# A change to a kernel

A Trainium2 kernel in raw Bass. Each change is traced through the code before it is run; then its result is given, and at the end why.

## The inputs

From the reference program:

~~~python
kernel_name = 'mk_gnn_preln_d4_gnn_r32_3cae65'
~~~

The reference program's inputs, by name, type and shape:

~~~text
x: float32 [3125, 128]
src: int32 [50000]
dst: int32 [50000]
edge_attr_64: float32 [50000, 64]
edge_weight: float32 [50000]
L0_gnn_fc_w: float32 [128, 128]
L0_gnn_fc_b: float32 [128]
L0_gnn_conv_w: float32 [2, 128, 128]
L0_gnn_conv_b: float32 [2, 128]
L0_gnn_bn_gamma: float32 [3, 128]
L0_gnn_bn_beta: float32 [3, 128]
L1_gnn_W_node: float32 [128, 128]
L1_gnn_W_edge: float32 [128, 64]
L1_gnn_a: float32 [4, 96]
L2_gnn_Wq: float32 [128, 128]
L2_gnn_bq: float32 [128]
L2_gnn_Wk: float32 [128, 128]
L2_gnn_bk: float32 [128]
L2_gnn_Wv: float32 [128, 128]
L2_gnn_bv: float32 [128]
L2_gnn_Wo: float32 [128, 128]
L2_gnn_bo: float32 [128]
L3_gnn_Wt: float32 [2, 128, 128]
L3_gnn_bt: float32 [2, 128]
L3_gnn_Wg: float32 [2, 128]
L3_gnn_bg: float32 [2]
~~~

## The kernel

This version passes the check below. Parts that the changes do not touch are left out, as marked.

~~~python
import concourse.bass as bass
from concourse import mybir
from contextlib import ExitStack
F32 = mybir.dt.float32
BF16 = mybir.dt.bfloat16
I32 = mybir.dt.int32
U32 = mybir.dt.uint32
ALU = mybir.AluOpType
ACT = mybir.ActivationFunctionType
AX = mybir.AxisListType.X
P = 128
D = 128
N = 3125
E = 50000
NB = (N + P - 1) // P
NP = NB * P
TAIL = N - (NB - 1) * P
LANES = 125
# ... lines 19 to 22 left out
TILES = (E // P + NB + 15) // 16 * 16
# ... lines 24 to 30 left out
REC = 8
R_SRC, R_DST, R_W, R_E = 0, 1, 2, 4
# ... lines 33 to 35 left out
EPS = 1e-5
# ... lines 37 to 89 left out
def there(g, before=GROUPS):
    return not isinstance(g, int) or 0 <= g < before
def gnn_kernel(nc, x, src, dst, edge_attr, edge_weight, fc_w, fc_b, conv_w, conv_b, bn_gamma, bn_beta,
               W_node, W_edge, a_vec, Wq, bq, Wk, bk, Wv, bv, Wo, bo, Wt, bt, Wg, bg, out):
    ctx = ExitStack()
    with ctx:
        def sb(name, shape, dt=F32):
            return ctx.enter_context(nc.sbuf_tensor(name, shape, dt))
        def sem(name):
            return ctx.enter_context(nc.semaphore(name))
# ... lines 100 to 111 left out
        X = sb("X", [P, NB, D])
        HN = sb("HN", [P, NB, D])
# ... lines 114 to 116 left out
        FT = pool2[:, 13104 - NP:13104]
# ... lines 118 to 122 left out
        QKV = big[:, 0:3 * NP].rearrange("p (b f) -> p b f", b=NB)
        ACC = sb("ACC", [P, NB * AW])
        acc3 = ACC[:, :].rearrange("p (b f) -> p b f", b=NB)
        M = sb("M", [P, NB * H])
        m3 = M[:, :].rearrange("p (b h) -> p b h", b=NB)
        stat = sb("stat", [P, 8, NB])
        lnst = M[:, 0:NB * 6].rearrange("p (b s) -> p b s", s=6)
# ... lines 130 to 135 stand in the diff
        edgetab = sb("edgetab", [P, 1678])
        etab = edgetab[:, 0:PAIRS * (P + 1) // 2].bitcast(BF16).rearrange("p (a e) -> p a e", e=P + 1)
        wraw = edgetab[:, 0:7 * D].rearrange("p (k d) -> p k d", d=D)
        lane_diag = edgetab[:, 7 * D:9 * D].bitcast(BF16).rearrange("p (t n) -> p t n", n=P)
# ... lines 140 to 142 left out
        wT = sb("wT", [P, 8, D])
# ... lines 144 to 149 left out
        bqkv = sb("bqkv", [P, 3, D])
# ... lines 151 to 208 left out
        last = sb("last", [P, TILES])
# ... lines 210 to 237 left out
        psum = ctx.enter_context(nc.psum_tensor("psum", [P, 4096], F32))
        bank = [psum[:, 512 * i:512 * (i + 1)] for i in range(8)]
# ... lines 240 to 278 left out
        s_rk = sem("s_rk")
        s_perm = sem("s_perm")
        s_sorted = sem("s_sorted")
        s_sign = sem("s_sign")
        s_recs = sem("s_recs")
# ... lines 284 to 289 stand in the diff
        s_ft = sem("s_ft")
        s_made = sem("s_made")
        s_zt = sem("s_zt")
        s_side = sem("s_side")
        s_side_read = sem("s_side_read")
# ... lines 295 to 308 left out
        s_qkv = sem("s_qkv")
        s_q = sem("s_q")
        s_kv = sem("s_kv")
# ... lines 312 to 363 left out
        s_dve = sem("s_dve")
# ... lines 365 to 375 left out
        T_CH = [(c, min(4, NB - 4 * c)) for c in range((NB + 3) // 4)]
        HALF = 4
        LNS = {0: 0, 3: 1, 4: 2, 6: 3}
# ... lines 379 to 394 left out
        CHUNKS = len(T_CH)
        def flow(*lanes):
            for slot in range(CHUNKS + max(lag for lag, _ in lanes)):
                for lag, work in lanes:
                    if 0 <= slot - lag < CHUNKS:
                        work(*T_CH[slot - lag])
# ... lines 401 to 403 left out
        def _(sp):
            sp.dma_start(e_dst[:, :], dst.rearrange("(p c) -> p c", p=LANES)).then_inc(s_load_e, 16)
            sp.dma_start(e_src[:, :], src.rearrange("(p c) -> p c", p=LANES)).then_inc(s_load_e, 16)
            sp.dma_start(e_w[:, :], edge_weight.rearrange("(p c) -> p c", p=LANES)).then_inc(s_load_e, 16)
            for k in range(2):
                sp.dma_start(wedge[:, k, :], W_edge).then_inc(s_load_a, 16)
            sp.wait_ge(s_abd0, 1)
# ... lines 411 to 414 left out
            for i in range(2):
                sp.dma_start(ea[:, i, :], ea_v[:, i * 1024:(i + 1) * 1024]).then_inc(s_ea[i], 16)
            sp.wait_ge(s_recdef, 1)
            sp.dma_start(rec_rows, recS[:, :, :].rearrange("p t r -> p (t r)")).then_inc(s_recinit, 16)
            sp.wait_ge(s_recinit, 16)
            sp.wait_ge(s_consts, 1)
            sp.dma_start(X[:, 0:NB - 1, :], x[0:(NB - 1) * P, :].rearrange("(b p) f -> p b f", p=P)).then_inc(s_load_x, 16)
            sp.dma_start(X[0:TAIL, NB - 1, :], x[(NB - 1) * P:N, :]).then_inc(s_load_x, 16)
            for k, v in enumerate([fc_b, conv_b[0], conv_b[1], bn_gamma[0], bn_gamma[1], bn_gamma[2],
                                   bn_beta[0], bn_beta[1], bn_beta[2]]):
                sp.dma_start(cols[:, k:k + 1], v.rearrange("(p o) -> p o", o=1)).then_inc(s_load_w, 16)
            for k, v in enumerate([bo, bt[0], bt[1], Wg[0], Wg[1]]):
                sp.dma_start(cols[:, 9 + k:10 + k], v.rearrange("(p o) -> p o", o=1)).then_inc(s_load_w, 16)
            for k, v in enumerate([bq, bk, bv]):
                sp.dma_start(bqkv[:, k, :], v.rearrange("(o f) -> o f", o=1).broadcast_to([P, D])).then_inc(s_load_w, 16)
            sp.dma_start(bgb[:, :], bg.rearrange("(o f) -> o f", o=1).broadcast_to([P, 2])).then_inc(s_load_w, 16)
            TABS = {0: TAB[:, :, 0:D], 1: TAB[:, :, 0:D], 2: TAB[:, :, 0:D + 4],
                    3: QKV[:, :, D:3 * D], 4: TAB[:, :, 0:D], 5: TAB[:, :, 0:D]}
            def store(to, of, landed, c, n):
                if n == 4:
                    sp.dma_start(to[c * 4 * P:(c + 1) * 4 * P, :].rearrange("(b p) f -> p b f", p=P), of[:, 4 * c:4 * c + 4, :]).then_inc(landed, 16)
                else:
                    sp.dma_start(to[c * 4 * P:N, :], of[0:TAIL, 4 * c, :]).then_inc(landed, 16)
            assert T_CH[-1] == (CHUNKS - 1, 1)
            for c, n in T_CH:
                sp.wait_ge(s_table, c + 1)
                store(tab_dram[0], TABS[0], s_stored[0], c, n)
            for r in range(3):
                sp.wait_ge(s_scat[r], 16 * G * ((COLS // G - 1 - r) // 3 + 1))
            sp.dma_start(recU[:, 0:EARLY, :].rearrange("p t r -> p (t r)"), rec_rows[:, 0:EARLY * REC]).then_inc(s_recf, 16)
            sp.dma_start(recU[:, EARLY:TILES, :].rearrange("p t r -> p (t r)"), rec_rows[:, EARLY * REC:TILES * REC]).then_inc(s_recl, 16)
# ... lines 446 to 452 stand in the diff
                if k == 1:
                    sp.wait_ge(s_dTc, 1)
                    tiles = dst_dram.rearrange("g (t e) -> (g t) e", e=P)
                    sp.dma_start(tiles[0:3 * P, :].rearrange("(c p) e -> p c e", p=P), dTb[:, 0:3, :]).then_inc(s_dst, 16)
                    sp.dma_start(tiles[3 * P:TILES, :], dTb[0:TILES - 3 * P, 3, :]).then_inc(s_dst, 16)
                    sp.wait_ge(s_dst, 32)
                if k in HEADS:
                    n0 = groups_before(k, ("part",))
                    for g in range(GROUPS):
                        if n0 or g >= 4:
                            sp.wait_ge(s_sq, n0 + g - 3)
                        sp.dma_start(dstb[:, g % 4, :, :].rearrange("p t n -> p (t n)"),
                                     dst_dram[g:g + 1, :].broadcast_to([P, G * P])).then_inc(s_dstb[g % 4], 16)
            for c, n in T_CH:
                sp.wait_ge(s_table, CHUNKS * (len(PASSES) - 1) + c + 1)
                store(out, X, s_out, c, n)
            sp.wait_ge(s_out, 16 * CHUNKS)
            for k in range(len(PASSES)):
                sp.wait_ge(s_stored[k], 16 * CHUNKS)
        @block.gpsimd
        def _(pool):
# ... lines 474 to 494 left out
            for k in range(len(PASSES)):
                pool.wait_ge(s_stored[k], 16 * CHUNKS)
# ... lines 497 to 518 left out
        def _(act):
            done = [0]
# ... lines 521 to 524 left out
            def link(ins):
                done[0] += 1
                ins.then_inc(s_act, 1)
                act.wait_ge(s_act, done[0])
            def positive(c, n):
                act.wait_ge(s_nodes, c + 1)
                f = FT[:, c * 512:c * 512 + n * P]
                nc.scalar.activation(f, f, ACT.Relu).then_inc(s_sum_in, 1)
            def spread_degrees(which, to):
# ... lines 534 to 536 left out
                for c, n in T_CH:
                    act.wait_ge(s_spread, CHUNKS * which + c + 1)
                    nc.scalar.activation(to[:, c * 512:c * 512 + n * P], bank[c % 2][:, 0:n * P], ACT.Copy).then_inc(s_spreadc, 1)
            def turned(stage, func=ACT.Copy):
                def work(c, n):
                    g = before(stage, c, TURNED)
                    act.wait_ge(s_turned, g + 1)
                    nc.scalar.activation(FT[:, c * 512:c * 512 + n * P], bank[g % 2][:, 0:n * P], func).then_inc(s_ft, 1)
                return work
            def made(stage, bias=None):
                def work(c, n):
                    g = before(stage, c, MADE)
                    act.wait_ge(s_made, g + 1)
                    to, of = ZT[:, c * 512:c * 512 + n * P], made_bank(stage, c)[:, 0:n * P]
                    if bias is None:
                        nc.scalar.activation(to, of, ACT.Copy).then_inc(s_zt, 1)
                    else:
                        nc.scalar.activation(to, of, ACT.Identity, bias=bias).then_inc(s_zt, 1)
                return work
            def gates(stage):
                def work(c, n):
                    g = before(stage, c, SIDE)
# ... lines 559 to 564 stand in the diff
            act.wait_ge(s_blk, 1)
            for i in range(NB - LOWER):
                if i >= 2:
                    act.wait_ge(s_cum, i - 1)
                nc.scalar.activation(signed[i % 2], e_blk[:, :], ACT.Sign, scale=-1.0, bias=mid[0:LANES, i:i + 1],
                                     accum_out=cum[:, i:i + 1]).then_inc(s_cum, 1)
# ... lines 571 to 593 left out
            def sort_records():
# ... lines 595 to 599 left out
                for i in steps(act, PAIRS):
                    for half in range(2):
# ... lines 602 to 607 left out
                        for j in range(G):
                            nc.scalar.activation(signs[:, half, j, :], bank[j // 4][:, (j % 4) * P:(j % 4 + 1) * P], ACT.Sign,
                                                 scale=-1.0, bias=key[:, bass.ds(G * g + j, 1)],
# ... lines 611 to 621 left out
            def root():
                answer(stat[:, 3, :], stat[:, 2, :], ACT.Sqrt)
            def part_pass(k):
# ... lines 625 to 628 left out
                def transposed(g, half, slot, loads):
# ... lines 630 to 634 left out
                    nc.scalar.activation(o, dstb[:, slot, :, :].rearrange("p t n -> p (t n)"), ACT.Square,
                                         scale=-1.0, bias=lane[:, 0:1]).then_inc(s_sq, 1)
                    act.wait_ge(s_sq, n0 + g + 1)
                    nc.scalar.activation(o, o, ACT.Relu, scale=-1.0, bias=ones[:, 0:1]).then_inc(s_oht, 1)
                def run_edges(p, which):
                    if p0 or there(p - 2):
                        act.wait_ge(s_full, p0 + p - 1)
                    nc.scalar.activation(rst2[:, which, :], etab[:, bass.ds(p, 1), :].rearrange("p a e -> p (a e)"), ACT.Copy).then_inc(s_rst, 1)
                def block_edges(p, which):
                    if p0 or there(p - 2):
                        act.wait_ge(s_ref, 5 * (p0 + p - 1))
                    nc.scalar.activation(newblk[:, which, 0:SLOTS * heads].rearrange("p (h t) -> p h t", t=SLOTS),
                                         mreset[:, bass.ds(SLOTS * p, SLOTS)].unsqueeze(1).to_broadcast([P, heads, SLOTS]), ACT.Copy).then_inc(s_newb, 1)
                def onehots(g, half):
# ... lines 649 to 651 left out
                    for j in range(G):
                        one = recS[:, bass.ds(G * g + j, 1), :].rearrange("p t r -> p (t r)")
                        nc.scalar.activation(OHF[:, half, j, :], iota[:, 0:P], ACT.Square, scale=-1.0,
                                             bias=one[:, R_DST:R_DST + 1]).then_inc(s_osq, 1)
                    act.wait_ge(s_osq, G * (n0 + g + 1))
                    o = OHF[:, half, :, :].rearrange("p t n -> p (t n)")
                    nc.scalar.activation(o, o, ACT.Relu, scale=-1.0, bias=ones[:, 0:1]).then_inc(s_ohf, 1)
                def exponents(p):
# ... lines 660 to 665 left out
                    for half in range(2):
# ... lines 667 to 671 left out
                        if k == 3:
                            nc.scalar.activation(to[:, :, sw + heads], last[:, bass.ds(2 * G * p + G * half, G)], ACT.Copy, scale=BIG).then_inc(s_mx, 1)
# ... lines 674 to 683 left out
                def factors(p, which):
# ... lines 685 to 688 left out
                    nc.scalar.activation(bank[6][:, 0:SLOTS * heads], factor[:, which, 0:SLOTS * heads], ACT.Exp).then_inc(s_factor, 1)
# ... lines 690 to 711 left out
                if k == 2:
                    act.wait_ge(s_kept, PAIRS)
                    for b0 in range(0, NB, G):
                        n = min(G, NB - b0)
                        _, lasts = nc.values_load_multi_w_load_instructions(
                            tlast_i[0:1, b0:b0 + n], engines=[act.engine], min_val=0, max_val=(PAIRS - 1) * 4 * SLOTS + SLOTS - 1,
                            skip_runtime_bounds_check_because="a block's last tile has a row of the table")
# ... lines 719 to 722 left out
            for c, n in enumerate([4, 3]):
                act.wait_ge(s_wt, c + 1)
                nc.scalar.activation(wT[:, 4 * c:4 * c + n, :].rearrange("p b f -> p (b f)"), bank[c][:, 0:n * P], ACT.Copy).then_inc(s_wtc, 1)
            root(); root()
            for layer in range(3):
                if layer == 0:
                    root()
                    flow((0, turned(0, ACT.Relu)), (1, only(0, root)), (1, made(0, cols[:, 0:1])))
                else:
                    flow((0, made(layer, cols[:, layer:layer + 1])))
                answer(bnv[:, 3:4], bnv[:, 2:3], ACT.Sqrt)
                act.wait_ge(s_bnv, layer + 1)
                for c, n in T_CH:
                    to = HT if layer == 0 else FT
                    nc.scalar.activation(to[:, c * 512:c * 512 + n * P], ZT[:, c * 512:c * 512 + n * P], ACT.Relu,
                                         scale=bnv[:, 5:6], bias=bnv[:, 6:7]).then_inc(s_relu, 1)
# ... lines 739 to 750 stand in the diff
            root()
            flow((0, turned(6, ACT.Relu)), (1, only(0, root)), (1, made(6, cols[:, 10:11])), (2, gates(6)))
            flow((0, positive), (2, made(7, cols[:, 11:12])), (3, gates(7)))
        @block.tensor
        def _(pe):
            def turn(stage):
                def work(c, n):
                    g = before(stage, c, TURNED)
                    if stage in LNS:
                        pe.wait_ge(s_normed, NB * LNS[stage] + 4 * c + n)
                    else:
                        pe.wait_ge(s_divided, c + 1)
                    if g >= 2:
                        pe.wait_ge(s_ft, g - 1)
                    for q in range(n):
                        last = nc.tensor.transpose(bank[g % 2][:, q * P:(q + 1) * P], HN[:, 4 * c + q, :], ident[:, :])
                    last.then_inc(s_turned, 1)
                return work
            def make(stage, w):
                def work(c, n):
                    g = before(stage, c, MADE)
                    if stage in (1, 2):
                        pe.wait_ge(s_weighted, before(stage, c, SUMS) + 1)
                    elif stage == 7:
                        pe.wait_ge(s_sum_in, c + 1)
                    else:
                        pe.wait_ge(s_ft, before(stage, c, TURNED) + 1)
                    if g >= 2:
                        pe.wait_ge(s_zt, g - 1)
                    nc.tensor.matmul(made_bank(stage, c)[:, 0:n * P], w, FT[:, c * 512:c * 512 + n * P], start=True, stop=True).then_inc(s_made, 1)
                return work
            def side(stage, of, column, width):
                def work(c, n):
                    g = before(stage, c, SIDE)
                    if stage == 3:
                        pe.wait_ge(s_ft, before(stage, c, TURNED) + 1)
                    else:
                        pe.wait_ge(s_zt, before(stage, c, MADE) + 1)
                    if g >= 2:
                        pe.wait_ge(s_side_read, g - 1)
                    if stage == 7 and c < 2:
                        pe.wait_ge(s_weighted, before(stage, 0, SUMS) + 4 + c)
                    for q in range(n):
                        last = nc.tensor.matmul(side_bank(stage, c)[:, q * width:(q + 1) * width], of[:, (4 * c + q) * P:(4 * c + q + 1) * P], column,
                                                start=True, stop=True)
                    last.then_inc(s_side, 1)
                return work
            def back(stage):
                def work(c, n):
                    g = before(stage, c, MADE)
                    if stage == 0:
                        pe.wait_ge(s_relu, c + 1)
                    elif stage < 3:
                        pe.wait_ge(s_hadd, CHUNKS * (stage - 1) + c + 1)
                    else:
                        pe.wait_ge(s_zt, g + 1)
                    if g >= 2:
                        pe.wait_ge(s_taken, g - 1)
                    if stage == 7 and c < 2:
                        pe.wait_ge(s_weighted, before(stage, 0, SUMS) + 2 + c)
                    of = HT if stage < 3 else ZT
                    for q in range(n):
                        last = nc.tensor.transpose(back_bank(stage, c)[:, q * P:(q + 1) * P], of[:, (4 * c + q) * P:(4 * c + q + 1) * P], ident[:, :])
                    last.then_inc(s_back, 1)
                return work
# ... lines 816 to 820 left out
            def spread_degrees(which):
                if which:
                    pe.wait_ge(s_sums, 3 * groups_before(len(PASSES), ("part",)))
                for c, n in T_CH:
                    g = CHUNKS * which + c
                    if c >= 2:
                        pe.wait_ge(s_spreadc, g - 1)
                    for q in range(n):
                        last = nc.tensor.matmul(bank[c % 2][:, q * P:(q + 1) * P], ident[0:NB, 4 * c + q:4 * c + q + 1].to_broadcast([NB, P]),
                                                degrees[:, which, :], start=True, stop=True)
                    last.then_inc(s_spread, 1)
# ... lines 832 to 843 stand in the diff
                nc.tensor.matmul(bank[6][:, 32:32 + NB], ones[0:LANES, :], tot[:, :], start=True, stop=True).then_inc(s_pre, 1)
            pe.wait_ge(s_consts, 1)
            pe.wait_ge(s_load_a, 16 * 14)
            nc.tensor.matmul(bank[7][:, 0:4], wedge[:, :, :].rearrange("p a f -> p (a f)"), abd[:, 8:12], start=True, stop=True).then_inc(s_uemm, 1)
            pe.wait_ge(s_ue, 1)
            prefixes()
            def edge_transposes(g, half, buf):
                if there(g - 2):
                    pe.wait_ge(s_eaTc, g - 1)
                for j in range(4):
                    last = nc.tensor.transpose(bank[half][:, j * LANES:(j + 1) * LANES],
                                               ea[:, buf, half * 512 + j * P:half * 512 + (j + 1) * P], ident[0:LANES, 0:LANES])
                last.then_inc(s_eaT, 1)
            def edge_products(g, half):
# ... lines 858 to 860 left out
                for j in range(4):
                    last = nc.tensor.matmul(bank[2 + half][0:LANES, 8 * j:8 * j + 8],
                                            eaT[:, half, j * LANES:(j + 1) * LANES], ue2[:, :], start=True, stop=True)
                last.then_inc(s_es, 1)
# ... lines 865 to 872 left out
            for i in rounds(pe, COLS // G // 10):
                for r in range(5):
                    for step in range(4):
                        buf, kind = 4 * r + step, step % 2
                        pe.wait_ge(s_hoh, 2 * (20 * i + buf + 1))
                        for j in range(G):
                            first = isinstance(i, int) and i == 0 and buf < 2 and j == 0
                            final = isinstance(i, int) and i > 0 and buf >= 18 and j == G - 1
                            last = nc.tensor.matmul(bank[6 - 2 * kind][:, 64:64 + NB], ohlo[buf][:, j, :], ohhi[buf][:, j, :],
                                                    start=first, stop=final)
                    last.then_inc(s_hmm, 1)
            def sort_keys(g, half):
# ... lines 885 to 887 left out
                for q in range(2):
                    nc.tensor.matmul(bank[q][:, :], onesb[:, :], lane_diag[:, :, :].rearrange("p t n -> p (t n)"),
                                     start=True, stop=False)
                    last = nc.tensor.matmul(bank[q][:, :], c128b[:, :],
                                            dgb[:, half, 4 * q:4 * q + 4, :].rearrange("p t n -> p (t n)"), start=False, stop=True)
                last.then_inc(s_keyb, 1)
            def sort_products(g, half):
# ... lines 895 to 897 left out
                for j in range(G):
                    for part in range(3):
                        last = nc.tensor.matmul(bank[2][:, REC * j:REC * (j + 1)], permb[:, half, j, :],
                                                rec3[part][:, bass.ds(REC * (G * g + j), REC)], start=(part == 0), stop=(part == 2))
                last.then_inc(s_sorted, 1)
# ... lines 903 to 907 left out
            def edge_columns():
                pe.wait_ge(s_dcol, 1)
                for c in range(4):
                    n = min(P, TILES - P * c)
                    last = nc.tensor.transpose(bank[7][0:n, P * c:P * c + P], dcol[:, P * c:P * c + n], ident[:, :])
                last.then_inc(s_dT, 1)
# ... lines 914 to 926 left out
            def sum_pass(k):
                if k in IN_PSUM:
                    return long_pass(k)
                for i in steps(pe, ITERS):
                    for q in range(RING):
# ... lines 932 to 936 left out
                        for j in range(G):
                            last = nc.tensor.matmul(bank[4 + 2 * (q % 2) + j // 4][:, (j % 4) * P:(j % 4 + 1) * P],
                                                    rows[:, q, j, :], OH[:, q, j, :], start=True, stop=True)
                        last.then_inc(s_part, 1)
# ... lines 941 to 944 left out
            def long_pass(k):
# ... lines 946 to 953 left out
                for g, slot, i in eights(pe, 1):
# ... lines 955 to 957 left out
                    for j in range(G):
                        one, row = OH8[slot][:, j, :], rows8[slot][:, j, :]
                        last = nc.tensor.matmul(psum[:, bass.ds(vals[j] * P, P)],
                                                row if k in FLIPPED else one, one if k in FLIPPED else row, start=False, stop=False)
                    if isinstance(g, int) and g == GROUPS - 1:
                        for c, _ in T_CH:
                            last = nc.tensor.matmul(bank[c][:, 0:1], zero[0:1, 0:P], zero[0:1, 0:1], start=False, stop=True)
                    last.then_inc(s_part, 1)
# ... lines 966 to 1026 left out
            for c, n in enumerate([4, 3]):
                for q in range(n):
                    last = nc.tensor.transpose(bank[c][:, q * P:(q + 1) * P], wraw[:, 4 * c + q, :], ident[:, :])
                last.then_inc(s_wt, 1)
            nc.tensor.matmul(bank[7][:, 8:16], wraw[:, 0, :], abd[:, 0:8], start=True, stop=True).then_inc(s_uemm, 1)
            pe.wait_ge(s_wtc, 2)
            for layer in range(3):
                if layer == 0:
                    flow((0, turn(0)), (1, make(0, wfc[:, 0, :])))
                else:
                    flow((0, make(layer, wfc[:, layer, :])))
                flow((0, back(layer)))
                if layer == 0:
                    degree_rows()
                    spread_degrees(0)
                if layer < 2:
                    sum_pass(layer)
            flow((0, turn(3)), (1, make(3, wT[:, 0, :])), (1, side(3, FT, ust[:, :], 8)), (2, back(3)))
# ... lines 1045 to 1052 stand in the diff
            flow((0, turn(6)), (1, make(6, wT[:, 5, :])), (2, side(6, ZT, cols[:, 12:13], 1)), (2, back(6)))
            sum_pass(4)
            flow((0, make(7, wT[:, 6, :])), (1, side(7, ZT, cols[:, 13:14], 1)), (1, back(7)))
            sum_pass(5)
        @block.vector
        def _(dve):
            done = [0]
            asked = [0]
            v = nc.vector
            def link(ins):
                done[0] += 1
                ins.then_inc(s_dve, 1)
                dve.wait_ge(s_dve, done[0])
            def queued(ins):
                done[0] += 1
                ins.then_inc(s_dve, 1)
# ... lines 1069 to 1074 left out
            dve.wait_ge(s_iota, 2)
            link(v.tensor_copy(iota[:, :], iota_i[:, :]))
            dve.sem_inc(s_iota, 1)
            link(v.tensor_copy(lane[:, :], lane_i[:, :]))
            link(v.tensor_scalar(ident[:, :], iota[:, 0:P], lane[:, 0:1], None, ALU.is_equal))
# ... lines 1080 to 1085 stand in the diff
            dve.sem_inc(s_consts, 1)
            dve.wait_ge(s_load_e, 48)
            link(v.tensor_single_scalar(e_int[:, :], e_dst[:, :], 7, ALU.arith_shift_right))
            link(v.tensor_copy(e_blk[:, :], e_int[:, :]))
            dve.sem_inc(s_blk, 1)
# ... lines 1091 to 1105 left out
            link(v.tensor_tensor(one_of[:, :, 1:SEG], e_blk[:, 0:FIRST].unsqueeze(1).to_broadcast([LANES, NB, FIRST]),
                                 iota[0:LANES, 0:NB].unsqueeze(2).to_broadcast([LANES, NB, FIRST]), ALU.is_equal))
# ... lines 1108 to 1185 left out
            for i in rounds(dve, COLS // G // 10):
                for r in range(5):
                    if there(i - 1):
                        dve.wait_ge(s_hmm, 5 * i + r - 4)
                    for both in range(2):
                        g = 10 * i + 2 * r + both
                        for kind, (blk, loc) in enumerate(((e_blk[:, :], rec[:, :, R_DST]), (e_sblk[:, :], e_sloc[:, :]))):
                            buf = 4 * r + 2 * both + kind
                            v.tensor_tensor(ohlo[buf], counting.unsqueeze(1).to_broadcast([LANES, G, P]),
                                            loc[:, bass.ds(G * g, G)].unsqueeze(2).to_broadcast([LANES, G, P]), ALU.is_equal).then_inc(s_hoh, 1)
                            v.tensor_tensor(ohhi[buf], counting[:, 0:NB].unsqueeze(1).to_broadcast([LANES, G, NB]),
                                            blk[:, bass.ds(G * g, G)].unsqueeze(2).to_broadcast([LANES, G, NB]), ALU.is_equal).then_inc(s_hoh, 1)
# ... lines 1198 to 1200 left out
            link(v.tensor_scalar(stat[:, 2, :], hist[:, 0, :], 1.0, None, ALU.max))
            ask()
            link(v.reciprocal(stat[:, 0, :], stat[:, 3, :]))
            link(v.tensor_scalar(stat[:, 1, :], hist[:, 0, :], 0.0, None, ALU.is_gt))
            link(v.tensor_tensor(dinv_in[:, :], stat[:, 0, :], stat[:, 1, :], ALU.mult))
            link(v.tensor_scalar(stat[:, 2, :], hist[:, 1, :], 1.0, None, ALU.max))
            ask()
            link(v.reciprocal(dinv_out[:, :], stat[:, 3, :]))
            dve.sem_inc(s_dinv, 1)
# ... lines 1210 to 1229 stand in the diff
                dve.sem_inc(s_sq_in, 1)
                asked[0] += 1
            def norm_answer(lo, hi):
                dve.wait_ge(s_sq_out, asked[0])
# ... lines 1234 to 1239 stand in the diff
                g = before(stage, c, MADE)
                dve.wait_ge(s_back, g + 1)
                return back_bank(stage, c)[:, 0:n * P].rearrange("p (b f) -> p b f", b=n)
            def add_to_x(stage):
                def work(c, n):
# ... lines 1245 to 1251 stand in the diff
            def weighted_nodes(layer, c, n):
                if 4 * P * (c + 1) > NP - TILES * REC // 2:
                    dve.wait_ge(s_sorted, GROUPS)
                v.tensor_tensor(feature_chunk(FT, c, n), sums_of(layer - 1, c, n), chunk_of(HN, c, n), ALU.mult).then_inc(s_weighted, 1)
# ... lines 1256 to 1259 left out
            def table_by_degree(stage):
                def work(c, n):
                    of = turned_back(stage, c, n)
                    v.tensor_tensor(TAB[:, 4 * c:4 * c + n, 0:D], of, dinv_in[:, 4 * c:4 * c + n].unsqueeze(2).to_broadcast([P, n, D]),
                                    ALU.mult).then_inc(s_taken, 1)
                    dve.wait_ge(s_taken, before(stage, c, MADE) + 1)
                    dve.sem_inc(s_table, 1)
                return work
            def residual(layer):
                def work(c, n):
                    dve.wait_ge(s_relu, CHUNKS * layer + c + 1)
                    h = HT[:, c * 512:c * 512 + n * P]
                    v.tensor_tensor(h, h, FT[:, c * 512:c * 512 + n * P], ALU.add).then_inc(s_hadd, 1)
                return work
            def head_table(c, n):
# ... lines 1275 to 1283 left out
                dve.wait_ge(s_dve, done[0])
                dve.sem_inc(s_table, 1)
            def gated_table(stage):
                def work(c, n):
                    of = turned_back(stage, c, n)
                    g = before(stage, c, SIDE)
                    if stage == 7:
                        v.tensor_copy(chunk_of(HN, c, n), of).then_inc(s_gate_in, 1)
                    dve.wait_ge(s_side_read, g + 1)
                    v.tensor_tensor(stat[:, 7, 4 * c:4 * c + n], stat[:, 6, 4 * c:4 * c + n], dinv_out[:, 4 * c:4 * c + n], ALU.mult).then_inc(s_gate_out, 1)
                    dve.wait_ge(s_gate_out, g - CHUNKS + 1)
                    if stage == 7:
                        dve.wait_ge(s_gate_in, c + 1)
                    v.tensor_tensor(TAB[:, 4 * c:4 * c + n, 0:D], of, stat[:, 7, 4 * c:4 * c + n].unsqueeze(2).to_broadcast([P, n, D]),
                                    ALU.mult).then_inc(s_taken, 1)
                    dve.wait_ge(s_taken, before(stage, c, MADE) + 1)
                    dve.sem_inc(s_table, 1)
                return work
            def with_neighbours(c, n):
                for b in range(4 * c, 4 * c + n):
                    queued(v.scalar_tensor_tensor(HN[:, b, :], sums_of(5, c, n)[:, b - 4 * c, :], dinv_out[:, b:b + 1], HN[:, b, :], ALU.mult, ALU.add))
                dve.wait_ge(s_dve, done[0])
            def heads_divided(total, heads):
                w = D // heads
                def work(c, n):
                    return v.tensor_tensor(chunk_of(HN, c, n).rearrange("p b (h d) -> p b h d", h=heads), total[:, 4 * c:4 * c + n, :, 0:w],
                                           total[:, 4 * c:4 * c + n, :, w].unsqueeze(3).to_broadcast([P, n, heads, w]), ALU.mult)
# ... lines 1311 to 1324 left out
            def diagonals(g, half):
                if there(g - 2):
                    dve.wait_ge(s_keyb, g - 1)
                v.tensor_tensor(dgb[:, half, :, :], ident_p.unsqueeze(1).to_broadcast([P, G, P]),
                                recU[:, bass.ds(G * g, G), R_DST].unsqueeze(2).to_broadcast([P, G, P]), ALU.mult).then_inc(s_dg, 1)
            def permutations(g, half):
# ... lines 1331 to 1333 left out
                v.tensor_tensor(permb[:, half, :, :], iota2_p.unsqueeze(1).to_broadcast([P, G, P]),
                                sgnsum[:, half, :].unsqueeze(2).to_broadcast([P, G, P]), ALU.is_equal).then_inc(s_rk, 1)
# ... lines 1336 to 1341 left out
            def edge_columns():
# ... lines 1343 to 1349 left out
                dve.wait_ge(s_dve, done[0])
# ... lines 1351 to 1361 left out
            def long_pass(k):
                parts = groups_before(k, ("sum",))
                lanes = bank[7][:, 0:P]
                def prepare(g, slot, numbers):
# ... lines 1366 to 1372 left out
                    else:
                        v.tensor_tensor(OH8[slot], numbers.unsqueeze(1).to_broadcast([P, G, P]),
                                        recS[:, bass.ds(G * g, G), R_DST].unsqueeze(2).to_broadcast([P, G, P]), ALU.is_equal).then_inc(s_ohw, 1)
                if k > 1:
                    queued(v.tensor_copy(lanes, iota[:, 0:P]))
                dve.wait_ge(s_dve, done[0])
# ... lines 1379 to 1396 left out
            def sum_pass(k, weighted):
# ... lines 1398 to 1419 left out
                dve.wait_ge(s_stored[0], 16 * CHUNKS)
# ... lines 1421 to 1438 left out
            def part_pass(k):
# ... lines 1440 to 1478 left out
                def runs_forward(p, which):
# ... lines 1480 to 1482 left out
                    v.tensor_tensor_scan(fwd[:, :], rst2[:, which, 0:P], bank[3][:, 0:P], 0.0, ALU.add, ALU.max).then_inc(s_runs, 1)
# ... lines 1484 to 1502 left out
                def weigh(p, half, slot):
# ... lines 1504 to 1509 left out
                    v.tensor_tensor(heads_of(weighed[k][:, half, :, :], k)[:, :, :, 0:w], part.rearrange("p t (h d) -> p t h d", h=heads),
                                    ex.unsqueeze(3).to_broadcast([P, G, heads, w]), ALU.mult).then_inc(s_msg, 1)
# ... lines 1512 to 1547 left out
                def reference_floor(p, which):
                    n, size = p0 + p, SLOTS * heads
                    dve.wait_ge(s_ref, 5 * n + 4)
                    v.tensor_scalar(factor[:, which, 0:size], top[:, 0:size], -200.0, None, ALU.max).then_inc(s_ref, 1)
                    dve.wait_ge(s_ref, 5 * n + 5)
                    dve.sem_inc(s_farg, 1)
                def rescale(p, which, first):
# ... lines 1555 to 1562 left out
                    v.tensor_tensor(heads_of(own, k), heads_of(own, k),
                                    f[:, 1:SLOTS, :].unsqueeze(3).to_broadcast([P, 2 * G, heads, w + 1]), ALU.mult).then_inc(s_scale, 1)
                def add(p, which, tile, blk):
# ... lines 1566 to 1571 left out
                    v.tensor_tensor(acc, acc, sums[k][:, which, tile, 0:sw], ALU.add).then_inc(s_sum, 1)
# ... lines 1573 to 1654 left out
            for layer in range(3):
# ... lines 1656 to 1660 left out
                else:
                    dve.wait_ge(s_spreadc, CHUNKS)
                    flow((0, lambda c, n: weighted_nodes(layer, c, n)), (2, lambda c, n: sorted_rows() if layer == 1 and c == 2 else None), (3, channel_stats))
                dve.wait_ge(s_dve, done[0])
# ... lines 1665 to 1672 left out
                if layer == 0:
                    flow((0, table_by_degree(0)))
                elif layer == 1:
                    flow((0, residual(1)), (2, table_by_degree(1)))
                else:
                    flow((0, residual(2)), (2, add_to_x(2)))
                if layer < 2:
                    sum_pass(layer, True)
            flow((0, head_table))
# ... lines 1682 to 1684 left out
            link(v.tensor_scalar(stat[:, 0, :], hist[:, 0, :], -1.0, float(E), ALU.mult, ALU.add))
            link(v.tensor_tensor(stat[:, 4:8, :], stat[:, 4:8, :], stat[:, 0, :].unsqueeze(1).to_broadcast([P, 4, NB]), ALU.mult))
            link(v.tensor_tensor(total[:, :, :, 32], total[:, :, :, 32], stat[:, 4:8, :].rearrange("p h b -> p b h"), ALU.add))
            link(v.reciprocal(total[:, :, :, 32], total[:, :, :, 32]))
            divided = heads_divided(total, 4)
# ... lines 1690 to 1701 stand in the diff
            divided = heads_divided(total, 8)
            flow((0, lambda c, n: divided(c, n).then_inc(s_divided, 1)), (3, add_to_x(5)))
            flow((0, gated_table(6)))
            sum_pass(4, False)
            def next_nodes(c, n):
                to = feature_chunk(FT, c, n)
# ... lines 1708 to 1710 left out
            dve.wait_ge(s_spreadc, 2 * CHUNKS)
            flow((0, next_nodes), (4, gated_table(7)))
            sum_pass(5, False)
            def result(c, n):
                with_neighbours(c, n)
                link(v.scalar_tensor_tensor(chunk_of(X, c, n), chunk_of(HN, c, n), 0.0, chunk_of(X, c, n), ALU.max, ALU.add))
                dve.sem_inc(s_table, 1)
            flow((0, result))
# ... lines 1719 to 1737 left out
~~~

## The check

Each version is built for the chip and then run in the instruction-level simulator with its race detector on. The run must end, and the outputs must be finite and agree with the reference within bounds. A version can fail by a data race, a semaphore race, a deadlock, NaN or inf, wrong values, a read of memory that it has not written, or a refusal by the build. The simulator fills memory that was never written with NaN and refuses most reads of bytes that still belong to an earlier tile.

## Change 1, to the kernel above

~~~diff
--- before.py
+++ after.py
@@ -130,6 +130,7 @@
         meanvar = stat[:, 0:2, :].rearrange("p a b -> p (a b)").rearrange("p (b s) -> p b s", s=2)
         bnst = sb("bnst", [P, 7, 6])
         bnv = sb("bnv", [P, 8])
+        epsilon = sb("epsilon", [P, 1])
         hist = sb("hist", [P, 2, NB])
         dinv_in = sb("dinv_in", [P, NB])
         dinv_out = sb("dinv_out", [P, NB])
@@ -284,6 +285,9 @@
         s_wt = sem("s_wt")
         s_wtc = sem("s_wtc")
         s_normed = sem("s_normed")
+        s_var = sem("s_var")
+        s_root = sem("s_root")
+        s_shift = sem("s_shift")
         s_nodes = sem("s_nodes")
         s_divided = sem("s_divided")
         s_turned = sem("s_turned")
@@ -446,7 +450,7 @@
             for k in range(1, len(PASSES)):
                 for c, n in T_CH:
                     if k == 3:
-                        sp.wait_ge(s_kv, 4 * c + n)
+                        sp.wait_ge(s_kv, 2 * c + (n + 1) // 2)
                     else:
                         sp.wait_ge(s_table, CHUNKS * (k if k < 3 else k - 1) + c + 1)
                     store(tab_dram[k], TABS[k], s_stored[k], c, n)
@@ -559,6 +563,18 @@
                     act.wait_ge(s_side, g + 1)
                     nc.scalar.activation(stat[:, 6, 4 * c:4 * c + n], side_bank(stage, c)[:, 0:n], ACT.Tanh,
                                          bias=bgb[:, stage - 6:stage - 5]).then_inc(s_side_read, 1)
+                return work
+            def rooted(stage):
+                def work(c, n):
+                    lo, hi = 4 * c, 4 * c + n
+                    act.wait_ge(s_var, NB * (LNS[stage] - 1) + hi)
+                    nc.scalar.activation(stat[:, 3, lo:hi], meanvar[:, lo:hi, 1], ACT.Sqrt, bias=epsilon[:, 0:1]).then_inc(s_root, 1)
+                return work
+            def scaled(stage):
+                def work(c, n):
+                    act.wait_ge(s_shift, CHUNKS * (LNS[stage] - 1) + c + 1)
+                    for b in range(4 * c, 4 * c + n):
+                        nc.scalar.activation(HN[:, b, :], X[:, b, :], ACT.Identity, scale=stat[:, 4, b:b + 1], bias=stat[:, 5, b:b + 1]).then_inc(s_normed, 1)
                 return work
             def only(chunk, work):
                 return lambda c, n: work() if c == chunk else None
@@ -739,12 +755,10 @@
                 if layer == 0:
                     spread_degrees(0, hn1)
                     sort_records()
-            root()
-            flow((0, turned(3, ACT.Relu)), (1, only(0, root)), (1, made(3)))
+            flow((0, rooted(3)), (1, scaled(3)), (2, turned(3, ACT.Relu)), (3, made(3)))
             part_pass(2)
             answer(stat[:, 4:8, :].rearrange("p h b -> p b h"), m3[:, :, 0:4], ACT.Exp, scale=-1.0)
-            root()
-            flow((0, turned(4, ACT.Relu)), (1, only(0, root)))
+            flow((0, rooted(4)), (1, scaled(4)), (2, turned(4, ACT.Relu)))
             part_pass(3)
             spread_degrees(1, HT)
             flow((0, turned(5)), (1, made(5, cols[:, 9:10])))
@@ -832,12 +846,24 @@
                 pe.wait_ge(s_spreadc, CHUNKS * (which + 1))
             def products(c, n):
                 pe.wait_ge(s_ft, before(4, c, TURNED) + 1)
-                for b in range(4 * c, 4 * c + n):
-                    if b >= 4:
-                        pe.wait_ge(s_q, b - 3)
-                        pe.wait_ge(s_kv, b - 3)
-                    nc.tensor.matmul(bank[4 + b % 4][:, 0:3 * D], FT[:, b * P:(b + 1) * P], wT[:, 1:4, :].rearrange("p a f -> p (a f)"),
-                                     start=True, stop=True).then_inc(s_qkv, 1)
+                for h in range(0, n, 2):
+                    r = 2 * c + h // 2
+                    if r >= 4:
+                        pe.wait_ge(s_kv, r - 3)
+                    for q in range(min(2, n - h)):
+                        b = 4 * c + h + q
+                        last = nc.tensor.matmul(bank[4 + r % 4][:, 2 * D * q:2 * D * (q + 1)], FT[:, b * P:(b + 1) * P],
+                                                wT[:, 2:4, :].rearrange("p a f -> p (a f)"), start=True, stop=True)
+                    last.then_inc(s_qkv, 1)
+            def queries():
+                pe.wait_ge(s_kv, 2 * CHUNKS - 1)
+                for c, n in T_CH:
+                    if c >= 4:
+                        pe.wait_ge(s_q, c - 3)
+                    for q in range(n):
+                        b = 4 * c + q
+                        last = nc.tensor.matmul(bank[4 + c % 4][:, q * D:(q + 1) * D], FT[:, b * P:(b + 1) * P], wT[:, 1, :], start=True, stop=True)
+                    last.then_inc(s_qkv, 1)
             def prefixes():
                 pe.wait_ge(s_tot, LOWER + 1)
                 nc.tensor.matmul(bank[6][:, 0:NB], tri[0:LANES, :], tot[:, :], start=True, stop=True)
@@ -1045,8 +1071,8 @@
             pe.wait_ge(s_feat, 1)
             part_pass(2)
             flow((0, turn(4)), (1, products))
-            pe.wait_ge(s_q, NB)
-            pe.wait_ge(s_kv, NB)
+            queries()
+            pe.wait_ge(s_q, CHUNKS)
             part_pass(3)
             spread_degrees(1)
             flow((0, turn(5)), (1, make(5, wT[:, 4, :])), (2, back(5)))
@@ -1080,6 +1106,7 @@
             link(v.tensor_scalar(tri[:, :], iota[:, 0:P], lane[:, 0:1], None, ALU.is_gt))
             link(v.memset(ones[:, :], 1.0))
             link(v.memset(ue2[:, :], 0.0))
+            link(v.memset(epsilon[:, :], EPS))
             link(v.memset(X[:, NB - 1, :], 0.0))
             link(v.tensor_scalar(mid[:, :], iota[:, LOWER - 1:NB - 1], 0.5, None, ALU.add))
             link(v.memset(cum[:, NB - LOWER:NB - LOWER + 1], float(COLS)))
@@ -1210,20 +1237,20 @@
             def per_node(s):
                 return s.unsqueeze(2).to_broadcast([P, NB, D])
             ft3 = FT[:, :].rearrange("p (b f) -> p b f", b=NB)
-            def norm_stats(c, n):
+            def norm_stats(c, n, half=HALF):
                 for b in range(4 * c, 4 * c + n):
                     queued(v.bn_stats(lnst[:, b, :], X[:, b, :]))
                 dve.wait_ge(s_dve, done[0])
                 for b in range(4 * c, 4 * c + n):
                     queued(v.bn_aggr(meanvar[:, b, :], lnst[:, b, :]))
-                if c + 1 == HALF:
-                    norm_ask(0, 4 * HALF)
+                if c + 1 == half:
+                    norm_ask(0, 4 * half)
                 elif c + 1 == CHUNKS:
-                    norm_ask(4 * HALF, NB)
-                if c == HALF:
-                    norm_answer(0, 4 * HALF)
+                    norm_ask(4 * half, NB)
+                if c == half:
+                    norm_answer(0, 4 * half)
                 elif c + 1 == CHUNKS:
-                    norm_answer(4 * HALF, NB)
+                    norm_answer(4 * half, NB)
             def norm_ask(lo, hi):
                 dve.wait_ge(s_dve, done[0])
                 link(v.tensor_scalar(stat[:, 2, lo:hi], meanvar[:, lo:hi, 1], EPS, None, ALU.add))
@@ -1234,6 +1261,21 @@
                 link(v.reciprocal(stat[:, 4, lo:hi], stat[:, 3, lo:hi]))
                 for b in range(lo, hi):
                     v.tensor_scalar(HN[:, b, :], X[:, b, :], meanvar[:, b, 0:1], stat[:, 4, b:b + 1], ALU.subtract, ALU.mult).then_inc(s_normed, 1)
+            def inverse(which, c, n):
+                lo, hi = 4 * c, 4 * c + n
+                dve.wait_ge(s_root, CHUNKS * which + c + 1)
+                link(v.reciprocal(stat[:, 4, lo:hi], stat[:, 3, lo:hi]))
+                v.scalar_tensor_tensor(stat[:, 5, lo:hi], meanvar[:, lo:hi, 0], -1.0, stat[:, 4, lo:hi], ALU.mult, ALU.mult).then_inc(s_shift, 1)
+            def spread_of(which, c, n):
+                if c:
+                    inverse(which, c - 1, 4)
+                for b in range(4 * c, 4 * c + n):
+                    queued(v.bn_stats(lnst[:, b, :], X[:, b, :]))
+                dve.wait_ge(s_dve, done[0])
+                for b in range(4 * c, 4 * c + n):
+                    v.bn_aggr(meanvar[:, b, :], lnst[:, b, :]).then_inc(s_var, 1)
+                if c == CHUNKS - 1:
+                    inverse(which, c, n)
             def chunk_of(t, c, n):
                 return t[:, 4 * c:4 * c + n, :]
             def turned_back(stage, c, n):
@@ -1245,7 +1287,10 @@
                     of = turned_back(stage, c, n)
                     v.tensor_tensor(chunk_of(X, c, n), chunk_of(X, c, n), of, ALU.add).then_inc(s_taken, 1)
                     dve.wait_ge(s_taken, before(stage, c, MADE) + 1)
-                    norm_stats(c, n)
+                    if stage == 2:
+                        spread_of(0, c, n)
+                    else:
+                        norm_stats(c, n)
                 return work
             def feature_chunk(t, c, n):
                 return t[:, c * 512:c * 512 + n * P].rearrange("p (b f) -> p b f", b=n)
@@ -1690,12 +1735,18 @@
             def add_divided(c, n):
                 link(divided(c, n))
                 link(v.tensor_tensor(chunk_of(X, c, n), chunk_of(X, c, n), chunk_of(HN, c, n), ALU.add))
-                norm_stats(c, n)
+                spread_of(1, c, n)
             flow((0, add_divided))
-            for b in range(NB):
-                dve.wait_ge(s_qkv, b + 1)
-                v.scalar_tensor_tensor(HN[:, b, :], bank[4 + b % 4][:, 0:D], 0.25, bqkv[:, 0, :], ALU.mult, ALU.add).then_inc(s_q, 1)
-                v.tensor_tensor(QKV[:, b, D:3 * D], bank[4 + b % 4][:, D:3 * D], bqkv[:, 1:3, :].rearrange("p a f -> p (a f)"), ALU.add).then_inc(s_kv, 1)
+            for c, n in T_CH:
+                for h in range(0, n, 2):
+                    r, m = 2 * c + h // 2, min(2, n - h)
+                    dve.wait_ge(s_qkv, r + 1)
+                    v.tensor_tensor(QKV[:, 4 * c + h:4 * c + h + m, D:3 * D], bank[4 + r % 4][:, 0:2 * D * m].rearrange("p (b f) -> p b f", b=m),
+                                    bqkv[:, 1:3, :].rearrange("p a f -> p (a f)").unsqueeze(1).to_broadcast([P, m, 2 * D]), ALU.add).then_inc(s_kv, 1)
+            for c, n in T_CH:
+                dve.wait_ge(s_qkv, 2 * CHUNKS - 1 + c + 1)
+                v.scalar_tensor_tensor(chunk_of(HN, c, n), bank[4 + c % 4][:, 0:n * D].rearrange("p (b f) -> p b f", b=n), 0.25,
+                                       bqkv[:, 0, :].unsqueeze(1).to_broadcast([P, n, D]), ALU.mult, ALU.add).then_inc(s_q, 1)
             total = part_pass(3)
             link(v.tensor_scalar(total[:, :, :, 16], total[:, :, :, 16], 1.0e-30, None, ALU.max))
             link(v.reciprocal(total[:, :, :, 16], total[:, :, :, 16]))
~~~

### Trace

1. Hunks in order.
 - `epsilon` [P,1] is added in SBUF.
 - Semaphores `s_var`, `s_root`, `s_shift` are added.
 - SP's wait for table 3 becomes `s_kv >= 2c+(n+1)//2`.
 - ACT gains `rooted` (reads `meanvar`, writes `stat[:,3]`) and `scaled` (reads `X`, `stat[:,4:6]`, writes `HN`, raises `s_normed`).
 - The ACT flows for stages 3 and 4 lose two `root()` calls each and gain lags.
 - PE `products` packs two key/value blocks per bank 4–7; `queries` is new; the final wait is `s_q >= CHUNKS`.
 - DVE gets the `epsilon` memset, `norm_stats(half)`, `inverse` and `spread_of`.
 - `add_to_x(2)` and `add_divided` call `spread_of`; the evacuation loop splits into key/value rounds and queries.

2. Constants: N=3125 gives NB=25, TAIL=53, CHUNKS=7, six chunks of 4 and one of 1. `epsilon` is set by `link(v.memset(epsilon[:, :], EPS))` before `dve.sem_inc(s_consts, 1)`. ACT later passes `act.wait_ge(s_blk, 1)`, which DVE raises after that, so the bias is written first. The growth is 4 bytes of data per partition.

3. Are handshake counts broken by the removed `root()` calls? Stage 2 formerly asked twice in `norm_ask` (c=3 and c=6), and so did `add_divided`. ACT answered twice in each flow. Both sides lose exactly two per stage. `norm_stats` remains for stages 0 and 5 with its default half. The counts balance.

4. Semaphore values. `s_var` rises 25 per stage: `NB*(LNS-1)+hi` is 4 for stage 3 chunk 0, 25 for its last chunk, 29 for stage 4 chunk 0 and 50 at the end. `s_root` and `s_shift` rise 7 per stage, and the waits are 1..7 and 8..14. `inverse(which)` uses 0 and 1, matching LNS 1 and 2 less one. `s_normed` is 25 from DVE, then 25+25 from ACT, then DVE again. Can the mixed engines satisfy a wait early? PE's wait for 75 precedes its last turn(4); `s_turned`, `s_ft` and `s_qkv` carry that to DVE before stage 5 raises it. The increments are ordered.

5. Could stage 3 deadlock? ACT slot s runs rooted(s), scaled(s-1), turned(s-2), made(s-3). At slot 2 turned(0) needs PE past back(2), whose chunk 6 needs `s_hadd` for chunk 6 and `s_taken` for chunk 4. DVE flow slot 6 runs residual(6), then add_to_x(4), which raises `s_taken` before `spread_of`. Reaching there needs inverse(2), hence root(2), which ACT gave at the start of slot 2. PE therefore proceeds to turn(3).

6. Last trip of the same flow. inverse(6) at the end of add_to_x(6) needs root(6) from ACT slot 6, before any `head_table`. ACT slot 5 needs PE turn chunk 3 and make chunk 2, both in PE slot 3, ahead of side chunk 2, whose index g=2 awaits `s_side_read >= 1`. Preceding back chunk 0 has g=21 and needs `s_taken >= 20`, met when stage-2 chunk 5 is taken, before inverse(4). ACT reaches root(6) while PE may stand at side(2); DVE then enters `head_table`. The wait closes with PE one call from trouble.

7. Stage 4: PE slot 3 issues turn(3) before products(2), whose r=4 waits `s_kv >= 1`. DVE writes key/values only after inverse(6), needing ACT slot 6. ACT slot 5 needs only turn(3), with `s_ft >= 16` from turned(1) in slot 3. Earlier rounds r=0..3 wait for nothing. This chain also ends.

8. PSUM in the rounds: r runs 0..12 in banks 4+r%4. Two outputs are 256 fp32 each, columns 0:256 and 256:512, exactly 2 KiB. The second `start=True` clears bits over the bank, but the Trainium skill's PSUM page says only bits are cleared, not data, and nothing accumulates. Reuse at r waits `s_kv >= r-3`, covering round r-4. The last round has m=1 and reads 256 columns.

9. `queries` waits `s_kv >= 13`, the full count, so no bank is still being read. Chunk c writes n*128 <= 512 columns in bank 4+c%4; c=4 waits `s_q >= 1`, c=6 waits 3. DVE waits `13+c+1`; the last is 20, matching PE's 13+7 increments. Then PE waits `s_q >= 7`. SP's values are 2,4,...,12,13, matching the blocks each chunk stores.

10. `HN` hazards. In `add_divided`, chunk c is linked into `X` before `spread_of(1,c)`, and ACT overwrites `HN` chunk c only after its shift, raised a chunk later. Query results overwrite `HN` after `s_qkv >= 14`, which follows all transposes of `HN`; the Trainium skill's TensorE page says MATMULs complete in program order. `X` is not changed again before add_to_x(5).

11. `stat` and `lnst`. `meanvar` is rows 0–1, roots row 3, inverses row 4, shifts row 5: no overlap. The exponentials in rows 4:8 are consumed by linked operations before `inverse(1)` rewrites them. `inverse` sees its own `bn_aggr` through `s_var`, ACT, then `s_root`; its reciprocal is linked before the product. `bn_stats` is waited through `s_dve`. The Sqrt bias and Identity scale and bias are [P,1] operands, legal on ScalarE.

12. Values: `scaled` gives X*inv - mean*inv, the same normalisation. Query columns use `wT[:,1]`, scale 0.25 and `bqkv[:,0]`; keys and values use `wT[:,2:4]` and `bqkv[:,1:3]`. They agree with the former slices.

13. Does anything overwrite `FT` while `queries` reads it? Formerly the last `s_kv` meant all `FT` reads were done; now table 3 may be stored, gathers begun and `dstb` loaded while `queries` runs. `FT = pool2[:, 13104 - NP:13104]` shares its buffer, and the record area is shown to reach its tail. Which pass-3 buffers lie there is in lines left out. No printed line places a pass-3 gather, `dstb` or one-hot over `FT`, so this stays an open risk, not a finding.

14. The counts, banks and both tight wait chains close. The riskiest new access is the late `FT` read in `queries`; its banks are guarded by `pe.wait_ge(s_kv, 2 * CHUNKS - 1)`, but its SBUF aliasing is not settled by printed lines. If it failed, a data race would be first. The forecast is a pass.

Verdict before the run: it passes the check (chance of passing: 62 in 100).

### Result

The version passed the check. It also gave the right result on a Trainium2 chip.

## Why change 1 passed

A near version deadlocked:

~~~text
DeadlockException: Deadlock detected!
simulate(): machine quiescent with 27 timeline(s) still parked — deadlock:
  core 0 I-11827: parked on SemWait { wait: SyncWait { sync_type: semaphore, id: 150, ant_name: Some("s_turned"), wait_mode: sem_ge_imm, wait_value: Some(18), wait_reg: None }, receive_overhead_ns: 8 }
  core 0 I-19417: parked on SemWait { wait: SyncWait { sync_type: semaphore, id: 171, ant_name: Some("s_q"), wait_mode: sem_ge_imm, wait_value: Some(1), wait_reg: None }, receive_overhead_ns: 12 }
[cut]
~~~

From that version to this one (the hunks that bear on the fault; 3 others are left out):

~~~diff
--- before.py
+++ after.py
@@ -847,10 +847,22 @@
             def products(c, n):
                 pe.wait_ge(s_ft, before(4, c, TURNED) + 1)
-                for b in range(4 * c, 4 * c + n):
-                    if b >= 4:
-                        pe.wait_ge(s_q, b - 3)
-                        pe.wait_ge(s_kv, b - 3)
-                    nc.tensor.matmul(bank[4 + b % 4][:, 0:3 * D], FT[:, b * P:(b + 1) * P], wT[:, 1:4, :].rearrange("p a f -> p (a f)"),
-                                     start=True, stop=True).then_inc(s_qkv, 1)
+                for h in range(0, n, 2):
+                    r = 2 * c + h // 2
+                    if r >= 4:
+                        pe.wait_ge(s_kv, r - 3)
+                    for q in range(min(2, n - h)):
+                        b = 4 * c + h + q
+                        last = nc.tensor.matmul(bank[4 + r % 4][:, 2 * D * q:2 * D * (q + 1)], FT[:, b * P:(b + 1) * P],
+                                                wT[:, 2:4, :].rearrange("p a f -> p (a f)"), start=True, stop=True)
+                    last.then_inc(s_qkv, 1)
+            def queries():
+                pe.wait_ge(s_kv, 2 * CHUNKS - 1)
+                for c, n in T_CH:
+                    if c >= 4:
+                        pe.wait_ge(s_q, c - 3)
+                    for q in range(n):
+                        b = 4 * c + q
+                        last = nc.tensor.matmul(bank[4 + c % 4][:, q * D:(q + 1) * D], FT[:, b * P:(b + 1) * P], wT[:, 1, :], start=True, stop=True)
+                    last.then_inc(s_qkv, 1)
             def prefixes():
                 pe.wait_ge(s_tot, LOWER + 1)
@@ -1060,6 +1072,6 @@
             part_pass(2)
             flow((0, turn(4)), (1, products))
-            pe.wait_ge(s_q, NB)
-            pe.wait_ge(s_kv, NB)
+            queries()
+            pe.wait_ge(s_q, CHUNKS)
             part_pass(3)
             spread_degrees(1)
@@ -1726,8 +1738,14 @@
                 spread_of(1, c, n)
             flow((0, add_divided))
-            for b in range(NB):
-                dve.wait_ge(s_qkv, b + 1)
-                v.scalar_tensor_tensor(HN[:, b, :], bank[4 + b % 4][:, 0:D], 0.25, bqkv[:, 0, :], ALU.mult, ALU.add).then_inc(s_q, 1)
-                v.tensor_tensor(QKV[:, b, D:3 * D], bank[4 + b % 4][:, D:3 * D], bqkv[:, 1:3, :].rearrange("p a f -> p (a f)"), ALU.add).then_inc(s_kv, 1)
+            for c, n in T_CH:
+                for h in range(0, n, 2):
+                    r, m = 2 * c + h // 2, min(2, n - h)
+                    dve.wait_ge(s_qkv, r + 1)
+                    v.tensor_tensor(QKV[:, 4 * c + h:4 * c + h + m, D:3 * D], bank[4 + r % 4][:, 0:2 * D * m].rearrange("p (b f) -> p b f", b=m),
+                                    bqkv[:, 1:3, :].rearrange("p a f -> p (a f)").unsqueeze(1).to_broadcast([P, m, 2 * D]), ALU.add).then_inc(s_kv, 1)
+            for c, n in T_CH:
+                dve.wait_ge(s_qkv, 2 * CHUNKS - 1 + c + 1)
+                v.scalar_tensor_tensor(chunk_of(HN, c, n), bank[4 + c % 4][:, 0:n * D].rearrange("p (b f) -> p b f", b=n), 0.25,
+                                       bqkv[:, 0, :].unsqueeze(1).to_broadcast([P, n, D]), ALU.mult, ALU.add).then_inc(s_q, 1)
             total = part_pass(3)
             link(v.tensor_scalar(total[:, :, :, 16], total[:, :, :, 16], 1.0e-30, None, ALU.max))
~~~

The easiest place to break was stage 4, where DVE starts reading the product banks only after `flow((0, add_divided))` ends. Its last call is `inverse(1, 6, 1)`, which needs ACT's `rooted(6)` in slot 6. ACT gets there only after `turned(3)` in slot 5, which waits for `s_turned` 7+7+3+1 = 18.

In the near version PE's flow ran `turn(2)` and then `products(1)` in slot 2. Block 4 there waited `pe.wait_ge(s_q, b - 3)`, that is 1, so PE never issued `turn(3)`. DVE could not raise `s_q` before the last root. The two printed waits, `s_turned` 18 and `s_q` 1, fit this cycle: ACT waits for PE, PE for DVE, and DVE for ACT. The message does not name the engines; the code identifies them.

Now two blocks share a bank, so `if r >= 4` first holds at r = 4, in chunk 2. PE slot 3 issues `turn(3)` before `products(2)`. ACT then passes slot 5 and roots chunk 6 first in slot 6. DVE finishes, raises `s_kv`, and releases PE. Queries run afterwards, reusing banks 4 to 7 after `s_kv` reaches 13.

The deciding rule comes from the code: a wait must not stand ahead of work that its own increment needs.

The trace in hindsight. The forecast was right. Step 7 decided it: `turn(3)` precedes the first bank wait.

Step 7 is false in "Earlier rounds r=0..3 wait for nothing": `products` waits `s_ft` at 15 for chunk 0 and 16 for chunk 1. ACT's `turned(0)` and `turned(1)` supply these, so the chain still ends. The same step's "ACT slot 5 needs only turn(3)" holds for PE alone: `rooted(5)` also waits for `s_var` at 49 and `scaled(4)` for `s_shift` at 12, both of which DVE raises in its chunk 5, after the root of chunk 4 from ACT slot 4.

Step 10 is false in "raised a chunk later" for chunk 6: `if c == CHUNKS - 1:` raises its shift in the same call, still after the linked add to `X`.

Step 13 left the aliasing of `FT` open, because the pass-3 buffers are in left-out lines; the pass found no race there in the simulated run. The side handshake in step 6 also rests partly on left-out `head_table` lines.

To carry over. When a normalisation is moved to another engine chunk by chunk and the product banks are read only after the root of its last chunk, check that the consumer's first wait to reuse those banks stands after every transpose that the producer needs to reach that root.
